# A change to a kernel

A Trainium2 kernel in Tile for eight cores. Each change is traced through the code before it is run; then its result is given, and at the end why.

## The inputs

From the reference program:

~~~python
kernel_name = 'mk_cond_seq_d2_seqx_r4_20015c'
~~~

The reference program's inputs, by name, type and shape, before any split over the cores:

~~~text
x: bfloat16 [8, 512, 288]
cond_1152: bfloat16 [8, 288]
L0_cond_P: bfloat16 [288, 64]
L0_cond_W: bfloat16 [2016, 288]
L0_cond_b: bfloat16 [2016]
L1_cond_w_adaln: bfloat16 [288, 1728]
L1_cond_b_adaln: bfloat16 [1728]
L1_cond_w_qkv: bfloat16 [288, 864]
L1_cond_b_qkv: bfloat16 [864]
L1_cond_w_proj: bfloat16 [288, 288]
L1_cond_b_proj: bfloat16 [288]
L1_cond_w_gate: bfloat16 [288, 4]
L1_cond_w1: bfloat16 [4, 288, 1152]
L1_cond_b1: bfloat16 [4, 1152]
L1_cond_w2: bfloat16 [4, 1152, 288]
L1_cond_b2: bfloat16 [4, 288]
~~~

## The kernel

This version passes the check below. Parts that the changes do not touch are left out, as marked.

~~~python
import numpy as np
from concourse import mybir
import concourse.bass as bass
F = mybir.dt.float32
BF = mybir.dt.bfloat16
H = mybir.dt.float16
I32 = mybir.dt.int32
A = mybir.AluOpType
AF = mybir.ActivationFunctionType
AX = mybir.AxisListType
PSUM = bass.MemoryType.PSUM
C8 = ("core_a", "core_b", "hbm")
# ... lines 13 to 29 left out
def kernel(tc, ins, outs):
    nc = tc.nc
    V, S, T, G, SY = nc.vector, nc.scalar, nc.tensor, nc.gpsimd, nc.sync
# ... lines 33 to 36 left out
    mm = T.matmul
    x_in, cond_in = ins["x"], ins["cond_1152"]
    vdram = nc.dram_tensor("vflat", [8, 252], F, kind="Internal")
    with tc.tile_pool(name="res", bufs=1) as res, tc.tile_pool(name="wk", bufs=2) as wk:
        fr_pool = tc.tile_pool(name="fr", bufs=1)
        fr = fr_pool.__enter__()
        cond_sb = fr.tile([8, 288], BF, name="cond_sb")
        S.dma_start(out=cond_sb[:], in_=cond_in[:, :])
        identb = res.tile([128, 128], BF, name="identb")
        SY.dma_start(out=identb[:], in_=ident_dram[:, :])
        W_sb = fr.tile([126, 2, 288], BF, name="W_sb")
        S.dma_start(out=W_sb[:], in_=ins["L0_cond_W"][:, :].rearrange("(t p) c -> p t c", p=126))
        P_sb = res.tile([96, 3, 64], BF, name="P_sb")
# ... lines 50 to 52 left out
        bL0 = fr.tile([1, 252], BF, name="bL0")
# ... lines 54 to 56 left out
        x_sb = res.tile([128, 4, 288], BF, name="x_sb")
        SY.dma_start(out=x_sb[:], in_=x_in[0].rearrange("(c p) n -> p c n", p=128))
        pid = S.partition_id()
        wada = fr.tile([97, 3, 1728], BF, name="wada")
        SY.dma_start(out=wada[0:96, :, :], in_=ins["L1_cond_w_adaln"][:, :].rearrange("(k p) n -> p k n", p=96))
        wqkv = res.tile([128, 3, 864], BF, name="wqkv")
        SY.dma_start(out=wqkv[0:96, :, :], in_=ins["L1_cond_w_qkv"][:, :].rearrange("(k p) n -> p k n", p=96))
        SY.dma_start(out=wada[96:97, 2, :], in_=ins["L1_cond_b_adaln"][:].rearrange("(o f) -> o f", o=1))
        bq_r = fr.tile([4, 4, 32], BF, name="bq_r")
        bk_r = fr.tile([4, 4, 32], BF, name="bk_r")
        V.memset(bq_r[:], 0.0)
        V.memset(bk_r[:], 0.0)
        V.memset(bk_r[:, :, 18:19], 1.0)
        V.memset(bq_r[:, :, 18:19], -SHIFT * 18.0 ** 0.5)
        bqkv = ins["L1_cond_b_qkv"]
        SY.dma_start(out=bq_r[:, :, 0:18], in_=bqkv[0:288].rearrange("(g j d) -> g j d", g=4, j=4))
        SY.dma_start(out=bk_r[:, :, 0:18], in_=bqkv[288:576].rearrange("(g j d) -> g j d", g=4, j=4))
        bv_1 = fr.tile([1, 288], BF, name="bv_1")
        SY.dma_start(out=bv_1[:], in_=bqkv[576:864].rearrange("(o f) -> o f", o=1))
        wproj = fr.tile([97, 3, 288], BF, name="wproj")
        SY.dma_start(out=wproj[96:97, 0, :], in_=ins["L1_cond_b_proj"][:].rearrange("(o f) -> o f", o=1))
        SY.dma_start(out=wproj[0:96, :, :], in_=ins["L1_cond_w_proj"][:, :].rearrange("(k p) n -> p k n", p=96))
        wgate = res.tile([128, 2, 4], BF, name="wgate")
        SY.dma_start(out=wgate[:], in_=ins["L1_cond_w_gate"][0:256, :].rearrange("(k p) n -> p k n", p=128))
        wgr = res.tile([32, 4], BF, name="wgr")
        SY.dma_start(out=wgr[:], in_=ins["L1_cond_w_gate"][256:288, :])
        b1_r = fr.tile([36, 128], BF, name="b1_r")
        SY.dma_start(out=b1_r[:], in_=ins["L1_cond_b1"][:, :].rearrange("e (m p) -> (e m) p", p=128))
        b2_sb = res.tile([4, 288], BF, name="b2_sb")
        SY.dma_start(out=b2_sb[:], in_=ins["L1_cond_b2"][:, :])
        w1_sb = res.tile([128, 2, 4, 1152], BF, name="w1_sb")
        w1r = res.tile([96, 4, 1152], BF, name="w1r")
        w2_sb = res.tile([128, 36, 288], BF, name="w2_sb")
        idf = cst[0:64, 0:64]
        cmask = cst[0:64, 64:128]
        idm3 = cst[0:64, 128:192]
        mU = cst[0:64, 192:256]
        mL = cst[0:64, 256:320]
        id24 = cst[0:64, 320:384]
        nhalf = res.tile([128, 4], F, name="nhalf")
        V.memset(nhalf[:], -0.5)
        ones1 = res.tile([1, 128], BF, name="ones1")
        V.memset(ones1[:], 1.0)
        twos1 = fr.tile([1, 8], BF, name="twos1")
        V.memset(twos1[:], 2.0)
        identh = res.tile([128, 128], H, name="identh")
        V.tensor_copy(identh[:], identb[:])
        wqk = res.tile([128, 3, 2, 16, 32], BF, name="wqk")
        va = res.tile([128, 4, 16, 20], H, name="va")
        x_rot = res.tile([128, 4, 288], F, name="x_rot")
        hT = res.tile([128, 3, 512], H, name="hT")
        q_sb = res.tile([128, 4, 512], H, name="q_sb")
        k_sb = res.tile([128, 4, 512], H, name="k_sb")
        on = res.tile([128, 4, 288], H, name="on")
        x1 = res.tile([128, 4, 288], F, name="x1")
        modc = res.tile([128, 12], F, name="modc")
        b1c = res.tile([128, 36], F, name="b1c")
        zcol = res.tile([96, 1], F, name="zcol")
        V.memset(zcol[:], 0.0)
        gmsa = res.tile([128, 288], F, name="gmsa")
        gmlp = res.tile([128, 288], F, name="gmlp")
        bcol = res.tile([128, 8], F, name="bcol")
        wpg = res.tile([128, 3, 288], H, name="wpg")
        okq = res.tile([64, 4], F, name="okq")
        oka = res.tile([128, 2], F, name="oka")
        dens = res.tile([128, 4, 4, 4], F, name="dens")
        ones_f = res.tile([128, 1], F, name="ones_f")
        V.memset(ones_f[:], 1.0)
        sO = res.tile([97, 3], H, name="sO")
        V.memset(sO[96:97, :], 1.0)
        bvT = res.tile([97, 3], H, name="bvT")
        V.memset(bvT[96:97, :], 1.0)
        hd = 18.0 ** -0.5
        ET = mybir.EngineType
        R = {}
        def mod_columns(psp, tag, stage, **kw):
            mc = psp.tile([128, 6], F, name="mc_ps", tag=tag, **kw)
            for vi in range(2):
                v6 = (0, 1, 3, 4)[2 * stage + vi]
                for m in range(3):
                    ci = 3 * vi + m
                    w = 96 if stage == 0 else 128
                    col = 288 * v6 + w * m
                    for k in range(3):
                        kk = 97 if k == 2 else 96
                        if stage == 0 or m < 2:
                            mm(mc[0:w, ci:ci + 1], lhsT=wada[0:kk, k, col:col + w], rhs=R["sO"][0:kk, k:k + 1],
                               start=(k == 0), stop=(k == 2))
                        else:
                            for r in range(3):
                                mm(mc[32 * r:32 * r + 32, ci:ci + 1], lhsT=wada[0:kk, k, col:col + 32],
                                   rhs=R["sO"][0:kk, k:k + 1], start=(k == 0), stop=(k == 2))
            if stage == 0:
                S.copy(modc[0:96, 0:3], mc[0:96, 0:3])
                S.activation(modc[0:96, 3:6], mc[0:96, 3:6], AF.Identity, bias=ones_f[0:96, 0:1])
            else:
                V.tensor_copy(modc[:, 6:8], mc[:, 0:2])
                V.tensor_copy(modc[0:96, 8:9], mc[0:96, 2:3])
                V.tensor_scalar(out=modc[:, 9:11], in0=mc[:, 3:5], scalar1=1.0, scalar2=None, op0=A.add)
                V.tensor_scalar(out=modc[0:96, 11:12], in0=mc[0:96, 5:6], scalar1=1.0, scalar2=None, op0=A.add)
        def proj_bias(psp, tag, **kw):
            bw_ps = psp.tile([128, 288], F, name="bw_ps", tag=tag, **kw)[96:97, :]
            for k in range(3):
                kk = 97 if k == 0 else 96
                mm(bw_ps, lhsT=R["bvT"][0:kk, k:k + 1], rhs=wproj[0:kk, k, :], start=(k == 0), stop=(k == 2))
            V.tensor_tensor(out=wpg[96:97, 0, :], in0=bw_ps, in1=gmsa[96:97, :], op=A.mult)
        def layernorm1(pool, psp, tags, mods=None):
            st = pool.tile([128, 4, 6], F, name="st", bufs=1)
            mv = pool.tile([128, 4, 2], F, name="mv", bufs=1)
            rs = pool.tile([128, 4], F, name="rs", bufs=1)
            nb = pool.tile([128, 4], F, name="nb", bufs=1)
            xh = pool.tile([128, 4, 288], H, name="xh", bufs=1)
            for b in range(2):
                for c in (2 * b, 2 * b + 1):
                    V.bn_stats(out=st[:, c, :], in_=x_rot[:, c, :])
                    V.bn_aggr(out=mv[:, c, :], in_=st[:, c, :])
                V.tensor_scalar(out=rs[:, 2 * b:2 * b + 2], in0=mv[:, 2 * b:2 * b + 2, 1], scalar1=1e-6, scalar2=None, op0=A.add)
                G.tensor_tensor(out=rs[:, 2 * b:2 * b + 2], in0=rs[:, 2 * b:2 * b + 2], in1=nhalf[:, 0:2], op=A.pow)
            for b in range(2):
                c0, c1 = 2 * b, 2 * b + 1
                V.scalar_tensor_tensor(out=nb[:, c1:c1 + 1], in0=mv[:, c1, 0:1], scalar=-1.0, in1=rs[:, c1:c1 + 1],
                                       op0=A.mult, op1=A.mult)
                V.tensor_scalar(out=xh[:, c0, :], in0=x_rot[:, c0, :], scalar1=mv[:, c0, 0:1], scalar2=rs[:, c0:c0 + 1],
                                op0=A.subtract, op1=A.mult)
                S.activation(xh[:, c1, :], x_rot[:, c1, :], AF.Identity, scale=rs[:, c1:c1 + 1], bias=nb[:, c1:c1 + 1])
            if mods:
                mods(0)
            for b in range(2):
                tp = psp.tile([96, 3, 256], H, name=f"tp{b}", tag=tags[b])
                for c in range(2):
                    for k in range(3):
                        T.transpose(out=tp[:, k, 128 * c:128 * c + 128], in_=xh[:, 2 * b + c, 96 * k:96 * k + 96], identity=identh[:])
                for k in range(3):
                    dst = hT[0:96, k, 256 * b:256 * b + 256]
                    if b == 0:
                        S.activation(dst, tp[:, k, :], AF.Identity, scale=modc[0:96, 3 + k:4 + k], bias=modc[0:96, k:k + 1])
                    else:
                        V.tensor_scalar(out=dst, in0=tp[:, k, :], scalar1=modc[0:96, 3 + k:4 + k],
                                        scalar2=modc[0:96, k:k + 1], op0=A.mult, op1=A.add)
        with tc.tile_pool(name="p1", bufs=2) as p1, \
             tc.tile_pool(name="ps1", bufs=1, space=PSUM) as ps1:
            def stt(out, in0, sc_, in1, op1=A.add):
# ... lines 199 to 201 left out
            def at(t, fn):
                plan.append((t, seq[0], fn))
                seq[0] += 1
            def silu2(rows, src_t, nm):
# ... lines 206 to 208 left out
                V.scalar_tensor_tensor(out=o[:], in0=th[:], scalar=1.0, in1=src_t[:], op0=A.add, op1=A.mult)
# ... lines 210 to 212 left out
            def v_b():
                wt_ps = ps1.tile([96, 3, 256], BF, name="wt_ps", tag="mi")
# ... lines 215 to 218 left out
                WT = p1.tile([96, 3, 252], BF, name="WT", bufs=1)
# ... lines 220 to 261 left out
            def n_gram():
# ... lines 263 to 267 left out
                V.tensor_tensor_reduce(out=junk[:], in0=g_ps[:], in1=idf, op0=A.mult, op1=A.add,
# ... lines 269 to 274 left out
            def n_pt():
                pt_ps = ps1.tile([64, 288], BF, name="pt_ps", tag="mi2")
# ... lines 277 to 283 left out
            def n_init():
# ... lines 285 to 290 left out
                V.scalar_tensor_tensor(out=Msb[:], in0=gd_ps[:], scalar=dsc[:, 0:1], in1=idm3, op0=A.mult, op1=A.add)
# ... lines 292 to 357 left out
            def x_t(k):
                def f():
                    if k == 0:
                        R["xT"] = p1.tile([96, 3, 512], BF, name="xT", bufs=1)
                    xt = ps1.tile([96, 512], BF, name="xt", tag="mi")
# ... lines 363 to 383 left out
            def n_check2():
                mx_ = p1.tile([64, 1], F, name="mchx", bufs=1)
                V.tensor_reduce(out=mx_[:], in_=R["mchk"][:], axis=AX.X, op=A.add)
# ... lines 387 to 401 left out
            def sweep(key, lowout, last=False, ahead=None):
                def f():
# ... lines 404 to 417 left out
                    V.tensor_tensor_reduce(out=jk[:], in0=src[:, 0:64], in1=idf, op0=A.mult, op1=A.add,
                                           scale=0.5, scalar=-0.5, accum_out=v_[:])
                    state["vp"], state["v"] = state.get("v"), v_
                    if last:
# ... lines 422 to 426 left out
                    V.tensor_scalar(out=hp[:], in0=v_[:], scalar1=-0.5, scalar2=v_[:, 0:1], op0=A.is_ge, op1=A.add)
# ... lines 428 to 432 left out
                return f
            for i in range(PRE):
                at((21.1, 22.98, 24.3)[i], sweep("wah", True, ahead="wah" if 0 < i < PRE - 1 else None))
            ts = 25.9
            ts = max(ts, t_w)
            for i in range(N16):
                at(ts, sweep("wbh", i < N16 - 1, ahead="wbh" if i < N16 - 1 else "WW"))
                ts += SWEEP
            for i in range(N32):
                at(ts, sweep("WW", False, last=(i == N32 - 1), ahead="WW" if i < N32 - 1 else None))
                ts += SWEEP + 0.6
            t_s = ts
            def e_a():
                Au = R["Au"]
                Am = p1.tile([64, 64], F, name="Am", bufs=1)
                stt(Am[:], Au[:], 0.5 / (1 << SQ), mU, op1=A.mult)
                G.tensor_copy(w1_sb[0:1, 0, :, 0:1], Au[0:1, 1:5].rearrange("p (e o) -> p e o", o=1))
                G.tensor_copy(w1r[:, 0, 0:1], zcol[:])
                G.tensor_copy(w2_sb[0:1, 0:36:9, 0:1], Au[0:1, 1:5].rearrange("p (e o) -> p e o", o=1))
                for e in range(4):
                    SY.dma_start(out=w1_sb[:, :, e, :], in_=ins["L1_cond_w1"][e, 0:256].rearrange("(k p) n -> p k n", p=128))
                for r in range(3):
                    SY.dma_start(out=w1r[32 * r:32 * r + 32, :, :], in_=ins["L1_cond_w1"][:, 256:288, :].rearrange("e p n -> p e n"))
                for e in range(4):
                    SY.dma_start(out=w2_sb[:, 9 * e:9 * e + 9, :], in_=ins["L1_cond_w2"][e].rearrange("(m p) n -> p m n", p=128))
                at_ps = ps1.tile([64, 64], F, name="at_ps", tag="ex")
                T.transpose(out=at_ps[:], in_=Am[:], identity=idf)
                B = p1.tile([64, 64], F, name="B", bufs=1)
                nB = p1.tile([64, 64], F, name="nB", bufs=1)
                V.tensor_tensor(out=B[:], in0=Am[:], in1=at_ps[:], op=A.subtract)
                V.tensor_tensor(out=nB[:], in0=at_ps[:], in1=Am[:], op=A.subtract)
                R["B"], R["nB"] = B, nB
            def e_b():
                B, nB = R["B"], R["nB"]
                B2 = p1.tile([64, 64], F, name="B2", bufs=1)
                e_ps = ps1.tile([64, 128], F, name="e_ps0", tag="ex")
                mm(e_ps[:, 0:64], lhsT=nB[:], rhs=B[:], start=True, stop=True)
                S.copy(B2[:], e_ps[:, 0:64])
                R["B2"] = B2
            def e_c():
                B, B2 = R["B"], R["B2"]
                e_ps = ps1.tile([64, 128], F, name="e_ps1", tag="ex")
                mm(e_ps[:, 0:64], lhsT=B2[:], rhs=B[:], start=True, stop=True)
# ... lines 476 to 489 left out
                G.tensor_tensor(out=q1[:], in0=B2q[:], in1=id24, op=A.add)
                G.tensor_tensor(out=e0[:], in0=B2e[:], in1=idf, op=A.add)
                G.tensor_tensor(out=o0[:], in0=B3o[:], in1=B[:], op=A.add)
                G.tensor_tensor(out=LL[:, 0:64], in0=e0[:], in1=o0[:], op=A.add)
# ... lines 494 to 506 left out
            def e_d2():
                e_ps = ps1.tile([64, 128], F, name="e_ps2", tag="ex")
                mm(e_ps[:], lhsT=R["B34"][:, 64:128], rhs=R["QQ"][:], start=True, stop=True)
                RR = p1.tile([64, 128], F, name="RR", tag="RR")
                V.tensor_tensor(out=RR[:], in0=e_ps[:], in1=R["LL"][:], op=A.add)
                R["RR"] = RR
            def e_q(last):
                def f():
                    RR = R["RR"]
                    e_ps = ps1.tile([64, 128], F, name="e_ps3", tag="ex")
                    if not last:
                        mm(e_ps[:, 0:64], lhsT=RR[:, 64:128], rhs=RR[:, 0:64], start=True, stop=True)
                    mm(e_ps[:, 64:128], lhsT=RR[:, 0:64], rhs=RR[:, 64:128], start=True, stop=True)
                    if last:
# ... lines 521 to 542 left out
            def a_bt():
                bc_ps = ps1.tile([128, 8], BF, name="bc_ps", tag="mi2")
# ... lines 545 to 548 left out
            def a_b1():
                b1_ps = ps1.tile([128, 36], BF, name="b1_ps", tag="mi2")
                T.transpose(out=b1_ps[:], in_=b1_r[:], identity=identb[0:36, 0:36])
                S.copy(b1c[:], b1_ps[:])
# ... lines 553 to 558 left out
            def mods(stage):
                mod_columns(ps1, "mc", 0)
            def a_g(v6, gt, k):
                def f():
                    if k == 0:
                        R["gp"] = ps1.tile([128, 288], F, name="gp", tag="mc")
# ... lines 565 to 572 left out
            for v6, gt, ts_ in ((2, gmsa, (17.0, 18.9, 20.8, 21.5)), (5, gmlp, (24.45, 29.16, 32.36, 35.56))):
# ... lines 574 to 614 left out
            def x_rotate():
# ... lines 616 to 622 left out
                V.tensor_scalar(out=sg[:], in0=sg0[:], scalar1=1.0, scalar2=None, op0=A.add)
# ... lines 624 to 630 left out
                layernorm1(p1, ps1, ("xp", "ex"), mods)
# ... lines 632 to 634 left out
                V.tensor_scalar(out=dv[:, 1:2], in0=state["v"][:], scalar1=0.5, scalar2=None, op0=A.add)
                V.tensor_tensor(out=dv[:], in0=dv[:], in1=dv[:], op=A.mult)
                V.tensor_scalar(out=dv[:, 0:1], in0=dv[:, 0:1], scalar1=9.0, scalar2=1e-13, op0=A.mult, op1=A.add)
# ... lines 638 to 644 left out
            with tc.manual_schedule(engines={ET.PE, ET.Activation, ET.DVE, ET.Pool}):
                for _, _, fn in sorted(plan, key=lambda p: (p[0], p[1])):
                    fn()
        def exact_rotation(pf, psf):
# ... lines 649 to 658 left out
            def sweeps(shift):
                V.memset(Uf[:], 0.0)
                V.memset(Lf[:], 0.0)
                with tc.For_i(0, 66, 1):
# ... lines 663 to 666 left out
                    V.tensor_tensor_reduce(out=tm[:], in0=s_ps[:, 0:64], in1=idf, op0=A.mult, op1=A.add,
                                           scale=0.5, scalar=(-0.5 if shift else 0.0), accum_out=vf[:])
                    if shift:
                        V.tensor_scalar(out=hf[:], in0=vf[:], scalar1=-0.5, scalar2=vf[:, 0:1], op0=A.is_ge, op1=A.add)
# ... lines 671 to 690 left out
            V.tensor_tensor(out=Y[:], in0=Lf[:], in1=idf, op=A.add)
            K, KT = Lf, pf.tile([64, 64], F, name="KT0")
            product(Lf[:], idf, KT[:])
            for n in range(5):
# ... lines 695 to 701 left out
                V.tensor_tensor(out=Y[:], in0=t_ps[:], in1=Y[:], op=A.add)
# ... lines 703 to 712 left out
            V.tensor_scalar(out=sg[:], in0=sg[:], scalar1=1.0, scalar2=None, op0=A.add)
# ... lines 714 to 729 left out
            for c in range(4):
                r_ps = psf.tile([128, 288], F, name="rf_", bufs=2)
                mm(r_ps[:], lhsT=zT[:, 128 * c:128 * c + 128], rhs=FV[:], start=True, stop=True)
                V.tensor_tensor(out=x_rot[:, c, :], in0=r_ps[:], in1=x_sb[:, c, :], op=A.add)
        PO = {"m": dict(offset=0), "n": dict(offset=14336)}
        def k_proj(g, hT, psp, tag, bufs, **kw):
            kp = psp.tile([128, 512], F, name="kp", tag=tag, bufs=bufs, **PO.get(tag, {}))
# ... lines 737 to 739 left out
            V.tensor_scalar(out=k_sb[:, g, :], in0=kp[:], scalar1=bcol[:, 4 + g:5 + g], scalar2=None, op0=A.add)
        def q_proj(g, h, psp, tag, bufs, on_act=False):
            qp = psp.tile([128, 256], F, name="qp", tag=tag, bufs=bufs, **PO.get(tag, {}))
# ... lines 743 to 746 left out
            if on_act:
                S.activation(dst, qp[:], AF.Identity, scale=hd, bias=bcol[:, g:g + 1])
            else:
                V.tensor_scalar(out=dst, in0=qp[:], scalar1=hd, scalar2=bcol[:, g:g + 1], op0=A.mult, op1=A.add)
        def v_proj(c, psp, tag, bufs):
            vp = psp.tile([128, 288], F, name="vp", tag=tag, bufs=bufs, **PO.get(tag, {}))
# ... lines 753 to 764 left out
                    for kc in range(4):
                        mm(op_[:, qc, j, 0:19], lhsT=ptile(kc, j, qc), rhs=va[:, kc, 4 * g + j, 0:19],
                           start=(kc == 0), stop=(kc == 3))
        oT = res.tile([128, 3, 256], H, name="oT")
        G.memset(oT[96:128, :, :], 0.0)
        G.memset(oT[96:97, 0, :], 1.0)
        def proj_a(h, psp, tag, bufs):
            tp = psp.tile([96, 3, 256], H, name="tpo", tag=tag, bufs=bufs, **PO.get(tag, {}))
            for c in range(2):
                for k in range(3):
                    T.transpose(out=tp[:, k, 128 * c:128 * c + 128], in_=on[:, 2 * h + c, 96 * k:96 * k + 96], identity=identh[:])
            V.tensor_copy(oT[0:96, :, :], tp[:])
        def proj_b(h, c, psp, tag, bufs):
            pp = psp.tile([128, 288], F, name="pp", tag=tag, bufs=bufs, **PO.get(tag, {}))
            for k in range(3):
                mm(pp[:], lhsT=oT[:, k, 128 * c:128 * c + 128], rhs=wpg[:, k, :], start=(k == 0), stop=(k == 2))
            V.tensor_tensor(out=x1[:, 2 * h + c, :], in0=pp[:], in1=x_rot[:, 2 * h + c, :], op=A.add)
        st2 = res.tile([128, 4, 6], F, name="st2")
        mv2 = res.tile([128, 4, 2], F, name="mv2")
        rs2 = res.tile([128, 4], F, name="rs2")
        xh2 = res.tile([128, 4, 288], H, name="xh2")
        hA = [res.tile([128, 2, 256], H, name=f"hA{h}") for h in range(2)]
        hR = [res.tile([96, 256], H, name=f"hR{h}") for h in range(2)]
        lg = res.tile([128, 4, 8], F, name="lg")
        V.memset(lg[:], -1e30)
        cw = res.tile([128, 4, 4], F, name="cw")
        acc = res.tile([128, 4, 288], F, name="acc")
        ysend = [res.tile([128, 288], BF, name=f"ysend{c}") for c in range(4)]
        def ln2_a(h):
            b = 2 * h
            for c in (b, b + 1):
                V.bn_stats(out=st2[:, c, :], in_=x1[:, c, :])
                V.bn_aggr(out=mv2[:, c, :], in_=st2[:, c, :])
            V.tensor_scalar(out=rs2[:, b:b + 2], in0=mv2[:, b:b + 2, 1], scalar1=1e-6, scalar2=None, op0=A.add)
            G.tensor_tensor(out=rs2[:, b:b + 2], in0=rs2[:, b:b + 2], in1=nhalf[:, 0:2], op=A.pow)
            for c in (b, b + 1):
                V.tensor_scalar(out=xh2[:, c, :], in0=x1[:, c, :], scalar1=mv2[:, c, 0:1], scalar2=rs2[:, c:c + 1],
                                op0=A.subtract, op1=A.mult)
        def ln2_b(h, psp, tag, bufs):
            tp = psp.tile([128, 3, 256], H, name="tph", tag=tag, bufs=bufs, **PO.get(tag, {}))
            for c in range(2):
                for k in range(2):
                    T.transpose(out=tp[:, k, 128 * c:128 * c + 128], in_=xh2[:, 2 * h + c, 128 * k:128 * k + 128], identity=identh[:])
                for r in range(3):
                    T.transpose(out=tp[32 * r:32 * r + 32, 2, 128 * c:128 * c + 128], in_=xh2[:, 2 * h + c, 256:288], identity=identh[:])
            for k in range(2):
                V.tensor_scalar(out=hA[h][:, k, :], in0=tp[:, k, :], scalar1=modc[:, 9 + k:10 + k],
                                scalar2=modc[:, 6 + k:7 + k], op0=A.mult, op1=A.add)
            V.tensor_scalar(out=hR[h][:], in0=tp[0:96, 2, :], scalar1=modc[0:96, 11:12], scalar2=modc[0:96, 8:9],
                            op0=A.mult, op1=A.add)
        def gate_a1(h, psp, tag, bufs, pool):
            lg_ps = psp.tile([128, 2, 4], F, name="lg_ps", tag=tag, bufs=bufs, **PO.get(tag, {}))
            for c in range(2):
                for k in range(2):
                    mm(lg_ps[:, c, :], lhsT=hA[h][:, k, 128 * c:128 * c + 128], rhs=wgate[:, k, :], start=(k == 0), stop=False)
                mm(lg_ps[:, c, :], lhsT=hR[h][0:32, 128 * c:128 * c + 128], rhs=wgr[:], start=False, stop=True)
            b = 2 * h
            lgh = lg[:, b:b + 2, :]
            V.tensor_copy(lgh[:, :, 0:4], lg_ps[:])
            mx = pool.tile([128, 2, 8], F, name="mx", bufs=1)
            for c in range(2):
                V.max(out=mx[:, c, :], in_=lgh[:, c, :])
            df = pool.tile([128, 2, 1], F, name="df", bufs=1)
            V.tensor_tensor(out=df[:], in0=mx[:, :, 0:1], in1=mx[:, :, 1:2], op=A.subtract)
            gst[h] = (lgh, mx, df)
        gst = {}
        def gate_a2(h, pool):
            lgh, mx, df = gst[h]
            b = 2 * h
            th = pool.tile([128, 2, 1], F, name="th", bufs=1)
            S.activation(th[:], df[:], AF.Tanh, scale=0.5)
# ... lines 836 to 842 left out
            V.tensor_tensor(out=m2[:], in0=m2[:], in1=m1[:], op=A.subtract)
            V.tensor_scalar(out=g1[:], in0=th[:], scalar1=0.5, scalar2=0.5, op0=A.mult, op1=A.add)
            V.tensor_scalar(out=g2[:], in0=th[:], scalar1=-0.5, scalar2=0.5, op0=A.mult, op1=A.add)
            V.tensor_tensor(out=m1[:], in0=m1[:], in1=g1[:].to_broadcast(bc4), op=A.mult)
            V.tensor_tensor(out=m2[:], in0=m2[:], in1=g2[:].to_broadcast(bc4), op=A.mult)
            V.tensor_tensor(out=cw[:, b:b + 2, :], in0=m1[:], in1=m2[:], op=A.add)
            cwb = pool.tile(bc4, BF, name="cwb", bufs=1)
            V.tensor_copy(cwb[:], cw[:, b:b + 2, :])
            gst[h] = cwb
        def gate_b(h, psp, tag, bufs, pool):
            cwb = gst[h]
            ct_ps = psp.tile([4, 256], BF, name="ct_ps", tag=tag, bufs=bufs, **PO.get(tag, {}))
            for c in range(2):
                T.transpose(out=ct_ps[:, 128 * c:128 * c + 128], in_=cwb[:, c, :], identity=identb[:])
            cwT = pool.tile([4, 256], BF, name="cwT", bufs=1)
            V.tensor_copy(cwT[:], ct_ps[:])
            return cwT
        def gate_c(h, c, cwT, psp, tag, bufs):
            bp = psp.tile([128, 288], F, name="bp", tag=tag, bufs=bufs, **PO.get(tag, {}))
# ... lines 862 to 901 stand in the diff
        flag = res.tile([1, 1], I32, name="flag")
        moe_engines = {ET.PE, ET.Activation, ET.DVE}
        ps3_pool = tc.tile_pool(name="ps3", bufs=1, space=PSUM)
        ps3 = ps3_pool.__enter__()
        p3_pool = tc.tile_pool(name="p3", bufs=1)
        p3 = p3_pool.__enter__()
        with tc.manual_schedule(engines={ET.PE, ET.Activation, ET.DVE, ET.Pool}):
            pts = {}
            def s_group(h, g, kp):
                pair = [ps3.tile([128, 2, 2, 256], F, name="sT", bufs=3, offset=4096) for _ in range(2)]
                for kk in range(2):
                    kc = 2 * kp + kk
                    for j in range(4):
                        mm(pair[j // 2][:, j % 2, kk, :], lhsT=k_sb[32 * j:32 * j + 19, g, 128 * kc:128 * kc + 128],
                           rhs=q_sb[32 * j:32 * j + 19, g, 256 * h:256 * h + 256], start=True, stop=True)
                return pair
            def do_pv(h, g):
                op_ = ps3.tile([128, 2, 4, 20], F, name="op_", tag="m", bufs=2, **PO["m"])
                pv_all(op_, lambda kc, j, qc: pts[(h, g, kc // 2, j // 2)][:, j % 2, kc % 2, 128 * qc:128 * qc + 128], h, g)
                V.tensor_copy(dens[:, 2 * h:2 * h + 2, g, :], op_[:, :, :, 18])
                normalise(op_, h, g, p3)
            M2 = (ps3, "m", 2)
            box = {}
            extras = {
# ... lines 926 to 934 left out
                8: [lambda: do_pv(0, 3), lambda: proj_bias(ps3, "m", bufs=2, **PO["m"])],
                9: [lambda: proj_a(0, *M2), lambda: mod_columns(ps3, "m", 1, bufs=2, **PO["m"])],
                10: [lambda: proj_b(0, 0, *M2), lambda: proj_b(0, 1, *M2), lambda: ln2_a(0)],
                11: [lambda: do_pv(1, 0)],
                12: [lambda: ln2_b(0, *M2)],
                13: [lambda: do_pv(1, 1), lambda: gate_a1(0, *M2, p3)],
# ... lines 941 to 946 left out
            for fn in extras[-1]:
                fn()
            for n, (h, g, kp) in enumerate(groups):
                cur = nxt
                for jp in range(2):
                    pt = p3.tile([128, 2, 2, 256], BF, name="pt", bufs=12)
# ... lines 953 to 956 left out
                for fn in extras.get(n, ()):
                    fn()
        def flags_a(pool):
            lo_t = pool.tile([128, 64], F, name="lo_t", bufs=1)
            hi_t = pool.tile([128, 64], F, name="hi_t", bufs=1)
            dflat = dens[:].rearrange("p a b c -> p (a b c)")
            V.tensor_scalar(out=lo_t[:], in0=dflat, scalar1=1e-28, scalar2=None, op0=A.is_ge)
            V.tensor_scalar(out=hi_t[:], in0=dflat, scalar1=1e30, scalar2=None, op0=A.is_le)
            V.tensor_tensor_reduce(out=lo_t[:], in0=lo_t[:], in1=hi_t[:], op0=A.mult, op1=A.add,
                                   scale=1.0, scalar=0.0, accum_out=oka[:, 0:1])
        def flags_b(psp, tag, bufs):
            fl_ps = psp.tile([128, 1], F, name="fl_ps", tag=tag, bufs=bufs, **PO.get(tag, {}))
            mm(fl_ps[:], lhsT=oka[:, 0:1].to_broadcast([128, 128]), rhs=ones_f[:], start=True, stop=False)
            mm(fl_ps[:], lhsT=okq[:, 0:1].to_broadcast([64, 128]), rhs=ones_f[0:64, :], start=False, stop=False)
            mm(fl_ps[:], lhsT=okq[:, 1:2].to_broadcast([64, 128]), rhs=ones_f[0:64, :], start=False, stop=True)
            V.tensor_scalar(out=fmine[:], in0=fl_ps[:].to_broadcast([128, 4]), scalar1=8192.0 + 128.0, scalar2=None, op0=A.not_equal)
        fmine = res.tile([128, 4], F, name="fmine")
        fall = res.tile([128, 8, 4], F, name="fall")
        def exchange_flags():
            with tc.collective(replica_groups=[list(range(8))], shared_outs=[fall[:]], sems=1) as cc:
                cc.remote_dma_broadcast_einops(fall[:], fmine[:], remote_sem=cc.sems[0], repeat="R p f -> S p R f")
                cc.wait_inc(cc.sems[0], 16, acquire=[fall[:]])
        def any_flag():
            V.tensor_reduce(out=flag[:], in_=fall[0:1, :, :].rearrange("p r f -> p (r f)"), axis=AX.X, op=A.max)
        evs = [res.tile([128, 8, 288], BF, name=f"every{c}") for c in range(4)]
        def send(cs, evs, ysend):
            with tc.collective(replica_groups=[list(range(8))], shared_outs=[evs[c][:] for c in cs], sems=len(cs)) as cc:
                for i, c in enumerate(cs):
                    cc.remote_dma_broadcast_einops(evs[c][:], ysend[c][:], remote_sem=cc.sems[i], repeat="R p f -> S p R f")
                for i, c in enumerate(cs):
                    cc.wait_inc(cc.sems[i], 16, acquire=[evs[c][:]])
                    SY.dma_start(out=outs[0][:, 128 * c:128 * c + 128, :].rearrange("r p n -> p r n"), in_=evs[c][:])
# ... lines 989 to 1017 stand in the diff
            with tc.tile_pool(name="pf", bufs=1) as pf:
                with tc.tile_pool(name="psf", bufs=1, space=PSUM) as psf:
                    exact_rotation(pf, psf)
                with tc.tile_pool(name="psg", bufs=1, space=PSUM) as psg:
                    layernorm1(pf, psg, ("qk", "qk"))
                    mt = pf.tile([128, 4, 128], H, name="mt")
                    G.memset(mt[:], 0.0)
                    for c in range(4):
                        v_proj(c, psg, "qk", 1)
                    for g in range(4):
                        k_proj(g, hT, psg, "qk", 1)
                        for h in range(2):
                            q_proj(g, h, psg, "qk", 1)
                        for qc in range(4):
                            for j in range(4):
                                sp = psg.tile([128, 512], F, name="sp", bufs=2)
                                mm(sp[:], lhsT=q_sb[32 * j:32 * j + 19, g, 128 * qc:128 * qc + 128],
                                   rhs=k_sb[32 * j:32 * j + 19, g, :], start=True, stop=True)
# ... lines 1036 to 1040 left out
                        V.tensor_tensor(out=qa[:], in0=mp[:], in1=q_sb[:, g, :], op=A.add)
                        fpt = {}
                        ops = [psg.tile([128, 2, 4, 20], F, name=f"opf{h}") for h in range(2)]
                        for jp in range(2):
                            for kc in range(4):
# ... lines 1046 to 1050 left out
                                pt = pf.tile([128, 2, 512], BF, name="ptf", bufs=4)
                                S.activation(pt[:], sT[:], AF.Exp)
                                fpt[(jp, kc)] = pt
                            for h in range(2):
                                for jj in range(2):
                                    for qc in range(2):
                                        for kc in range(4):
                                            q0 = 256 * h + 128 * qc
                                            mm(ops[h][:, qc, 2 * jp + jj, 0:19], lhsT=fpt[(jp, kc)][:, jj, q0:q0 + 128],
                                               rhs=va[:, kc, 4 * g + 2 * jp + jj, 0:19], start=(kc == 0), stop=(kc == 3))
                        for h in range(2):
                            normalise(ops[h], h, g, pf)
                with tc.tile_pool(name="psh", bufs=1, space=PSUM) as psh:
                    for h in range(2):
                        proj_a(h, psh, "n", 1)
                        for c in range(2):
                            proj_b(h, c, psh, "n", 1)
                        ln2_a(h)
                        ln2_b(h, psh, "n", 1)
                        gate_a1(h, psh, "n", 1, pf)
                        gate_a2(h, pf)
# ... lines 1072 to 1078 stand in the diff
~~~

## The check

Each version is built for the chip and then run in the instruction-level simulator with its race detector on. The run must end, and the outputs must be finite and agree with the reference within bounds. A version can fail by a data race, a semaphore race, a deadlock, NaN or inf, wrong values, a read of memory that it has not written, or a refusal by the build. The simulator fills memory that was never written with NaN and refuses most reads of bytes that still belong to an earlier tile. Tile gives a tile its slot at its first write; tiles of one tag take their slots in the order in which the code first writes them, while other ready work may be reordered; a deadlock over slots is found when the kernel is built.

## Change 1, to the kernel above

~~~diff
--- before.py
+++ after.py
@@ -862,40 +862,47 @@
             mm(bp[:], lhsT=cwT[:, 128 * c:128 * c + 128], rhs=b2_sb[:], start=True, stop=True)
             V.tensor_copy(acc[:, 2 * h + c, :], bp[:])
         hids = [res.tile([128, 9, 256], BF, name=f"hid{e}") for e in range(4)]
-        UNITS = ([("w1", 0, t) for t in range(3)] + [("w1", 1, t) for t in range(3)] + [("w2", 0, c) for c in range(2)]
-                 + [("w1", 2, t) for t in range(3)] + [("w2", 1, c) for c in range(2)] + [("w1", 3, t) for t in range(3)])
-        TAIL_UNITS = [("w2", 2, 0), ("w2", 3, 0), ("w2", 2, 1), ("w2", 3, 1)]
-        def moe(h, psp, units, hooks={}):
-            def w1(e, t):
-                hps = [psp.tile([128, 512], F, name="hp_", bufs=5, offset=4096)[:, 0:256] for _ in range(3)]
-                for r in range(3):
-                    m = 3 * t + r
+        hps = {}
+        def w1(h, ex, t, psp):
+            if t < 3:
+                for m in range(3 * t, 3 * t + 3):
+                    if m % 2 == 0:
+                        pair = psp.tile([128, 2, 256], F, name="hp_", bufs=5, offset=4096)
+                        hps[m], hps[m + 1] = pair[:, 0, :], pair[:, 1, :]
                     for k in range(2):
-                        mm(hps[r], lhsT=w1_sb[:, k, e, 128 * m:128 * m + 128], rhs=hA[h][:, k, :], start=(k == 0), stop=False)
-                for r in range(3):
-                    m = 3 * t + r
-                    mm(hps[r], lhsT=w1r[32 * r:32 * r + 32, e, 128 * m:128 * m + 128], rhs=hR[h][32 * r:32 * r + 32, :],
-                       start=False, stop=True)
-                for r in range(3):
-                    m = 3 * t + r
-                    S.activation(hids[e][:, m, :], hps[r], AF.Gelu_apprx_tanh, bias=b1c[:, 9 * e + m:9 * e + m + 1])
-            def w2(e, c):
-                cc_ = 2 * h + c
-                ep = psp.tile([128, 512], F, name="ep", bufs=2, offset=0)[:, 0:288]
-                for m in range(9):
-                    mm(ep, lhsT=hids[e][:, m, 128 * c:128 * c + 128], rhs=w2_sb[:, 9 * e + m, :],
-                       start=(m == 0), stop=(m == 8))
-                a_ = acc[:, cc_, :]
-                if e < 3:
-                    V.scalar_tensor_tensor(out=a_, in0=ep, scalar=cw[:, cc_, e:e + 1], in1=a_, op0=A.mult, op1=A.add)
-                if e == 2:
-                    V.tensor_tensor(out=a_, in0=a_, in1=gmlp[:], op=A.mult)
-                    V.tensor_tensor(out=a_, in0=a_, in1=x1[:, cc_, :], op=A.add)
-                if e == 3:
-                    V.scalar_tensor_tensor(out=last[c][:], in0=ep, scalar=cw[:, cc_, 3:4], in1=gmlp[:], op0=A.mult, op1=A.mult)
-                    V.tensor_tensor(out=ysend[cc_][:], in0=last[c][:], in1=a_, op=A.add)
-            for i, (kind, e, n) in enumerate(units):
-                (w1 if kind == "w1" else w2)(e, n)
+                        mm(hps[m], lhsT=w1_sb[:, k, ex, 128 * m:128 * m + 128], rhs=hA[h][:, k, :], start=(k == 0 and m % 2 == 0), stop=False)
+                return
+            for m in range(9):
+                r = m % 3
+                mm(hps[m], lhsT=w1r[32 * r:32 * r + 32, ex, 128 * m:128 * m + 128], rhs=hR[h][32 * r:32 * r + 32, :],
+                   start=False, stop=(m % 2 == 1 or m == 8))
+            for m in range(9):
+                S.activation(hids[ex][:, m, :], hps[m], AF.Gelu_apprx_tanh, bias=b1c[:, 9 * ex + m:9 * ex + m + 1])
+        def w2(h, ex, c, psp):
+            cc_ = 2 * h + c
+            ep = psp.tile([128, 512], F, name="ep", bufs=2, offset=0)[:, 0:288]
+            for m in range(9):
+                mm(ep, lhsT=hids[ex][:, m, 128 * c:128 * c + 128], rhs=w2_sb[:, 9 * ex + m, :],
+                   start=(m == 0), stop=(m == 8))
+            a_ = acc[:, cc_, :]
+            if ex < 3:
+                V.scalar_tensor_tensor(out=a_, in0=ep, scalar=cw[:, cc_, ex:ex + 1], in1=a_, op0=A.mult, op1=A.add)
+            if ex == 2:
+                V.tensor_tensor(out=a_, in0=a_, in1=gmlp[:], op=A.mult)
+                V.tensor_tensor(out=a_, in0=a_, in1=x1[:, cc_, :], op=A.add)
+            if ex == 3:
+                V.scalar_tensor_tensor(out=last[c][:], in0=ep, scalar=cw[:, cc_, 3:4], in1=gmlp[:], op0=A.mult, op1=A.mult)
+                V.tensor_tensor(out=ysend[cc_][:], in0=last[c][:], in1=a_, op=A.add)
+        def W1(h, ex):
+            return [(w1, h, ex, t) for t in range(4)]
+        def W2(h, ex):
+            return [(w2, h, ex, c) for c in range(2)]
+        UNITS = (W1(0, 0) + W1(0, 1) + W2(0, 0) + W1(0, 2) + W2(0, 1) + W1(0, 3) + W2(0, 2) + W1(1, 0) + W2(0, 3)
+                 + W1(1, 1) + W2(1, 0) + W1(1, 2) + W2(1, 1) + W1(1, 3)
+                 + [(w2, 1, ex, c) for c in range(2) for ex in (2, 3)])
+        def moe(psp, hooks={}):
+            for i, (fn, h, ex, n) in enumerate(UNITS):
+                fn(h, ex, n, psp)
                 for hk in hooks.get(i, ()):
                     hk()
         last = [res.tile([128, 288], F, name=f"last{c}") for c in range(2)]
@@ -989,29 +996,26 @@
         with tc.manual_schedule(engines=moe_engines):
             N1 = (ps3, "n", 1)
             hooks = {0: [lambda: do_pv(1, 3), lambda: gate_a2(0, p3)],
-                     1: [lambda: proj_a(1, *N1), lambda: flags_a(p3)],
+                     1: [lambda: flags_a(p3)],
                      2: [lambda: box.update(cwT=gate_b(0, *N1, p3))],
-                     3: [lambda: gate_c(0, 0, box["cwT"], *N1)],
-                     4: [lambda: gate_c(0, 1, box["cwT"], *N1)],
-                     5: [lambda: proj_b(1, 0, *N1)],
-                     6: [lambda: proj_b(1, 1, *N1), lambda: ln2_a(1), lambda: flags_b(*N1)],
+                     3: [lambda: proj_a(1, *N1)],
+                     4: [lambda: gate_c(0, 0, box["cwT"], *N1)],
+                     5: [lambda: gate_c(0, 1, box["cwT"], *N1)],
+                     6: [lambda: proj_b(1, 0, *N1)],
+                     7: [lambda: proj_b(1, 1, *N1), lambda: ln2_a(1)],
+                     8: [lambda: flags_b(*N1), exchange_flags],
                      10: [lambda: ln2_b(1, *N1)],
                      12: [lambda: gate_a1(1, *N1, p3)],
                      13: [lambda: gate_a2(1, p3)],
-                     15: [lambda: box.update(cwT=gate_b(1, *N1, p3))],
-                     16: [lambda: gate_c(1, 0, box["cwT"], *N1)],
-                     17: [lambda: gate_c(1, 1, box["cwT"], *N1)]}
-            moe(0, ps3, UNITS[:7], hooks)
-            exchange_flags()
-            moe(0, ps3, UNITS[7:] + TAIL_UNITS, {k - 7: v for k, v in hooks.items()})
-            any_flag()
+                     16: [lambda: box.update(cwT=gate_b(1, *N1, p3))],
+                     17: [lambda: gate_c(1, 0, box["cwT"], *N1)],
+                     18: [lambda: gate_c(1, 1, box["cwT"], *N1)],
+                     27: [lambda: send((0, 1), evs, ysend)],
+                     31: [any_flag]}
+            moe(ps3, hooks)
         p3_pool.__exit__(None, None, None)
         fr_pool.__exit__(None, None, None)
         ps3_pool.__exit__(None, None, None)
-        send((0, 1), evs, ysend)
-        with tc.tile_pool(name="ps6", bufs=1, space=PSUM) as ps6:
-            with tc.manual_schedule(engines=moe_engines):
-                moe(1, ps6, UNITS + TAIL_UNITS)
         bad = nc.values_load(flag[0:1, 0:1], min_val=0, max_val=1, skip_runtime_bounds_check_because="0 or 1 by construction")
         send((2, 3), evs, ysend)
         with tc.If(bad > 0):
@@ -1072,7 +1076,6 @@
                         cwT = gate_b(h, psh, "n", 1, pf)
                         for c in range(2):
                             gate_c(h, c, cwT, psh, "n", 1)
-                    for h in range(2):
-                        moe(h, psh, UNITS + TAIL_UNITS)
+                    moe(psh)
                 evs2 = [pf.tile([128, 8, 288], BF, name=f"again{c}") for c in range(4)]
                 send((0, 1, 2, 3), evs2, ysend)
~~~

### Trace

1. The hunks in order.
   - Hunk 1a: `w1` leaves the `moe` closure. Tag `hp_` becomes `[128, 2, 256]` F with `bufs=5, offset=4096`, holding two hidden blocks per tile. The dict `hps` carries tiles across four calls, t = 0 to 3.
   - Hunk 1b: `w2` takes `h, ex, c, psp`; its arithmetic is unchanged.
   - Hunk 1c: one `UNITS` list covers both halves, and `moe` loses its `h`.
   - Hunk 2: the hooks are renumbered. `exchange_flags`, `send((0, 1), ...)` and `any_flag` become hooks, and pool `ps6` goes.
   - Hunk 3: the fallback calls `moe(psh)` once.

2. Space of `hp_`. The old tile `[128, 512]` F is 2048 bytes per partition. The new one is 2·256·4 = 2048, also one bank. Five slots from 4096 end at 14336, where `n` begins; `ep` keeps 0 to 4096. Placement is unchanged.

3. Which tile holds which block? `if m % 2 == 0` allocates at m = 0, 2, 4, 6, 8.
   - t = 0 covers m = 0, 1, 2 and allocates (0,1) and (2,3).
   - t = 1 starts at m = 3 and finds `hps[3]` from m = 2.
   - t = 2 covers 6, 7, 8; the last tile's second half is never used.
   
   All four calls of one expert are adjacent in `UNITS`, with only hooks between them. No hook touches `hps`, so each key belongs to the right expert.

4. Do two groups in one bank wipe each other's partial sum? `start=(k == 0 and m % 2 == 0)` gives the first-matmul flag to block 0 only. It clears the bits of the whole bank over all four quadrants. Block 1 comes later with no flag, finds its 256 columns clear, and overwrites at k = 0 and adds at k = 1. This is the disjoint-column idiom of the Trainium skill's PSUM page. The remainder matmuls add onto set bits. `stop` falls on m = 1, 3, 5, 7, 8, before any activation reads. The accumulation arithmetic is sound.

5. The remainder loop for t = 3: `r = m % 3`, with `lhsT=w1r[32 * r:32 * r + 32, ...]` and `rhs=hR[h][32 * r:32 * r + 32, :]`. By block:
   - m = 0: r = 0, rows 0-31, pair 0.
   - m = 1: r = 1, rows 32-63, pair 0.
   - m = 2: r = 2, rows 64-95, pair 1.
   - m = 3: r = 0, rows 0-31, pair 1.
   - m = 4 and 5: r = 1 and 2, pair 2.
   - m = 6 and 7: r = 0 and 1, pair 3.
   - m = 8: r = 2, pair 4, alone.
   
   In the first four pairs, two consecutive instructions use different row tiles and write one bank over all 128 partitions.

6. Does queue order keep those two apart? The TensorE page of the Trainium skill says matmuls in different row groups run concurrently, starting about 4 ns apart. With N = 256, the m = 1 stream would start while m = 0 is still streaming. In-order completion does not prevent that overlap.
   
   The PSUM page says different row tiles cannot access the same bank at the same time, that software must order them, and that such writes raise the collision error. Disjoint columns (0-255 and 256-511) are no defence, since the limit is by bank and quadrant.

7. Does Tile insert an order? Its bank tracking serializes pairs on two different engines; two TensorE instructions get queue order only, with row tiles the stated exception. Between m = 0 and m = 1 there is no instruction of another engine, so no wait orders the two. The suspicion is not closed.

8. Was it so before? The old `hps` list made a separate `[128, 512]` tile for each r and sliced `[:, 0:256]`, so three row tiles hit three banks. `s_group` does likewise: for `32 * j` rows, `pair[j // 2][:, j % 2, kk, :]` gives each j its own 2 KiB bank. `gate_a1` uses only rows 0-31 for its remainder, and its other matmuls use all 128 rows, so it never alternates 32-row tiles. Packing blocks by `m % 2` while rows rotate by `m % 3` creates the new overlap.

9. The hook indices. Units: W1(0,0) 0-3, W1(0,1) 4-7, W2(0,0) 8-9, W1(0,2) 10-13, W2(0,1) 14-15, W1(0,3) 16-19, W2(0,2) 20-21, W1(1,0) 22-25, W2(0,3) 26-27, W1(1,1) 28-31, W2(1,0) 32-33, and the tail 44-47.
   - `gate_c(0, ...)` at 4 and 5 writes `acc` before unit 8 adds to it.
   - `ln2_b(1)` at 10 fills `hA[1]` and `hR[1]` before unit 22.
   - `gate_c(1, ...)` at 17 and 18 precedes unit 32.
   - `box["cwT"]` is set at 2, used at 4 and 5, set again at 16, used at 17 and 18.
   - `proj_a(1)` at 3 follows `do_pv(1, 3)` at 0, and `proj_b` at 6 and 7 follows it.
   
   All producers precede their readers.

10. Flags and sends. `flags_a` at 1 follows the last `dens` write at 0. `flags_b` and `exchange_flags` run at 8, and `any_flag` at 31 reads `fall` afterwards. `ysend[0]` and `ysend[1]` are written at 26 and 27 before `send((0, 1), ...)`. Each send has its own `cc.sems` and waits for 16. No new sharing of a semaphore is visible.

11. Reuse and slots. The next expert's first `hp_` tile needs the slot of pair 0, released by activations on m = 0 and 1, which depend only on matmuls issued earlier. No cycle forms. `hids[0]` is rewritten at 25, after W2(0,0) at 8-9, and Tile orders that pair. `last[c]` is consumed in the same call that writes it. In the fallback, `moe(psh)` runs after both gates, so `acc` and `cw` are ready.

12. Weighing. Numbers, slots and hooks hold. The one open fault is step 5's: adjacent matmuls on different row tiles write one PSUM bank with nothing between them, first at unit 3 on the main path and repeated for every expert. It precedes any output comparison. The remaining doubt is whether the detector treats row tiles of one engine as a conflict. The forecast is a PSUM bank conflict between the remainder matmuls of m = 0 and m = 1.

Verdict before the run: it fails with a data race (chance of passing: 20 in 100).

### Result

The version failed with a data race.

~~~text
concourse.bass_interp.WorkerRaceCondition: Worker process crashed during simulation: 1 (exit code 1), 2 (exit code 1), 3 (exit code 1), 4 (exit code 1), 5 (exit code 1), 6 (exit code 1), 7 (exit code 1), 8 (exit code 1)
Worker 1 raised bass_rust.PsumBankConflict: PSUM bank conflict (core 0): PE WRITE(hp__1479) and the earlier PE WRITE(hp__1479) both use PSUM bank 4, partitions 0-31, and nothing orders them: the earlier instruction is PE instruction #1304 and engine PE is only synchronized with PE instructions through #1274. PSUM collision: two Tensor Engine matmuls from different row tiles (stationary operands at SBUF partitions 0 and 32, tiling mode 32x128) write the same PSUM bank quadrant (partitions 0-127 and 0-127) without ordering. The PE array runs different row tiles of one tiling mode concurrently; o [cut]
Prior Instruction I-1566 :  PE Matmult out=[dt.float32@hp__1479_set:[[512, 128], [1, 256]]] in=[dt.float16@hR0_782_set:[[256, 32], [1, 256]], dt.bfloat16@w1r_148_set:[[4608, 32], [1, 128]]] start_tensor_calc=False stop_tensor_calc=False tile_size=(32, 128) tile_position=(0, 0) ldweights=False  layer=timed_kernel
Current Instruction I-1567 :  PE Matmult out=[dt.float32@hp__1479_set+256:[[512, 128], [1, 256]]] in=[dt.float16@hR0_782_set+8192:[[256, 32], [1, 256]], dt.bfloat16@w1r_148_set+147584:[[4608, 32], [1, 128]]] start_tensor_calc=False stop_tensor_calc=True tile_size=(32, 128) tile_position=(32, 0) ldweights=False  update:S[PE_88]+=2 layer=timed_kernel
Prior Instruction Traceback:
File "kernel.py", line 1015, in kernel
moe(ps3, hooks)
File "kernel.py", line 905, in moe
fn(h, ex, n, psp)
File "kernel.py", line 877, in w1
mm(hps[m], lhsT=w1r[32 * r:32 * r + 32, ex, 128 * m:128 * m + 128], rhs=hR[h][32 * r:32 * r + 32, :],
~~~

## Trying a fix

Step 5 found it: PE #1304 is the m = 0 remainder at rows 0-31, and I-1567 is m = 1 at rows 32-63, both in `hp__1479`, bank 4. Each pair needs one row tile; `w1r` and `hR[h]` hold three copies, so `r` may follow `m // 2`.

~~~diff
--- before.py
+++ after.py
@@ -874,5 +874,5 @@
                 return
             for m in range(9):
-                r = m % 3
+                r = (m // 2) % 3
                 mm(hps[m], lhsT=w1r[32 * r:32 * r + 32, ex, 128 * m:128 * m + 128], rhs=hR[h][32 * r:32 * r + 32, :],
                    start=False, stop=(m % 2 == 1 or m == 8))
~~~

The rows become 0, 0, 1, 1, 2, 2, 0, 0, 1, so each of the five banks sees one row tile and queue order suffices within it. Values stay, as the three copies are equal; slots and flags are untouched. The remaining risk is a fault the early stop hid, most likely around `send((0, 1), ...)` at 27, which now precedes `any_flag` at 31. A pass is more likely than not. Chance of passing: 77 in 100.

The patched version passed the check.

The run confirms that the patched version passes; it was not run on a chip. The patch cures the fault: both blocks of a bank now use one row tile, with packing, hooks and sends kept. It gives up the row-tile overlap within each of the four full pairs; 1 to 2, 3 to 4, 5 to 6 and 7 to 8 still change row tile, each across two banks. No other printed place needs the mend.

## Why change 1 failed

The deciding rule stands in the message and in the Trainium skill's PSUM page: different row tiles may not write one bank and quadrant at once, and software must order them. Before the change, a separate tile for each r kept them in different banks.

A chip would likely be harmed: the page measured error 1004 for such writes at four or more columns, and these have 256.

The trace in hindsight. The forecast was right, by the right cause. Steps 5 to 7 decided it: the row tiles by m, the concurrency of row groups, and Tile's lack of an order between two TensorE writes.

Step 12's doubt, whether the detector treats row tiles of one engine as a conflict, is settled by the message. Step 10's order of flags and sends and step 11's slots are borne out by the patched version, which keeps those lines and passes.

To carry over. When a change packs several matmul outputs into one PSUM bank, list the row tile of the stationary operand and the output quadrants for each matmul into that bank. Two different row tiles of one tiling mode that write the same quadrant of it need an order that the TensorE queue does not give.
